# A change to a kernel

A Trainium2 kernel in raw Bass. Each change is traced through the code before it is run; then its result is given, and at the end why.

## The inputs

From the reference program:

~~~python
kernel_name = 'mk_adj_preln_d2_adj_r2_b9e55c'
~~~

The reference program's inputs, by name, type and shape:

~~~text
x: float32 [5120, 64]
adj: float32 [5120, 5120]
L0_gnn_W_u: float32 [64, 64]
L0_gnn_diag_u: float32 [2048]
L0_gnn_par_u: float32 [2]
L0_gnn_W_i: float32 [64, 64]
L0_gnn_diag_i: float32 [3072]
L0_gnn_par_i: float32 [2]
L0_gnn_ln_gamma: float32 [64]
L0_gnn_ln_beta: float32 [64]
L1_gnn_W: float32 [64, 128]
~~~

## The kernel

This version passes the check below. Parts that the changes do not touch are left out, as marked.

~~~python
from contextlib import ExitStack
import concourse.bass as bass
from concourse import mybir
F32 = mybir.dt.float32
ALU = mybir.AluOpType
ACT = mybir.ActivationFunctionType
AX = mybir.AxisListType.X
P = 128
HALF = 64
BLK = 32
EPS = 1e-5
def gnn_kernel(nc, x, adj, w_u, diag_u, par_u, w_i, diag_i, par_i, gamma, beta, w_l1, out):
    N, E = x.shape
    N_USERS = diag_u.shape[0]
    assert E == HALF and w_l1.shape[0] == E
    TILES = N // P
# ... lines 17 to 27 stand in the diff
    QUARTER = N // 4
# ... lines 29 to 37 stand in the diff
        def bank(name):
# ... lines 39 to 74 stand in the diff
        gam = sb("gam", [P, E])
        bet = sb("bet", [P, E])
        s1 = sb("s1", [P, TILES])
# ... lines 78 to 99 stand in the diff
        const_t = sem("const_t")
        cen_ready = sem("cen_ready")
        sq_ready = sem("sq_ready")
        var_ready = sem("var_ready")
        std_ready = sem("std_ready")
        h0_ready = sem("h0_ready")
        h0T_psum = sem("h0T_psum")
        h0T_ready = sem("h0T_ready")
        hw_psum = sem("hw_psum")
# ... lines 109 to 121 stand in the diff
        hstd_ready = sem("hstd_ready")
        hvar_ready = sem("hvar_ready")
        c1_ready = sem("c1_ready")
        c1sq_ready = sem("c1sq_ready")
# ... lines 126 to 136 left out
        out_psum = sem("out_psum")
        o1_ready = sem("o1_ready")
        o2_ready = sem("o2_ready")
        obuf_ready = sem("obuf_ready")
# ... lines 141 to 147 stand in the diff
        def rows(ap, n):
# ... lines 149 to 189 stand in the diff
        def _(pool):
            pool.memset(ident[:, :], 0.0).then_inc(ident_step, 1)
            pool.memset(zero_w[:, :], 0.0).then_inc(zeros_ready, 1)
            pool.memset(hT[:, 0, :], 0.0).then_inc(zeros_ready, 1)
            pool.memset(center[:, :], 0.0).then_inc(ident_step, 1)
            pool.wait_ge(ident_step, 2)
            pool.affine_select(out=ident[:, :], in_=ident[:, :], compare_op=ALU.not_equal, fill=1.0,
                               base=0, pattern=[[-1, P]], channel_multiplier=1).then_inc(ident_step, 1)
            pool.wait_ge(const_full, 16 * 14)
            for k in range(CHUNKS):
                pool.wait_ge(h0_ready, k + 1)
                pool.tensor_tensor(res[:, tiles(k), :], xs[:, tiles(k), :], h0[:, tiles(k), :], ALU.add)\
                    .then_inc(pool_chain, 1)
                pool.wait_ge(pool_chain, k + 1)
                pool.tensor_tensor(res[:, tiles(k), :], res[:, tiles(k), :], rows(bet[:, :], CT), ALU.add)\
                    .then_inc(res_ready, 1)
            pool.wait_ge(f_ready, CHUNKS)
            for u in range(2):
                pool.tensor_copy(stage[:, u, :, :], f_sb[:, Q * u:Q * u + Q, :]).then_inc(stage_ready, 1)
            def store(R, u):
                pool.wait_ge(obuf_ready, R + 1)
                t = slice(Q * R, Q * R + Q) if isinstance(R, int) else bass.ds(R * Q, Q)
                pool.dma_start(out_v[:, t, :], obuf[:, u, :, :]).then_inc(stored[u], 16)
            with pool.Fori(0, GROUPS // 2 - 1) as it:
                for u in range(2):
                    store(it * 2 + u, u)
                    pool.wait_ge(fT_psum, it * 2 + (u + 1))
                    pool.tensor_copy(stage[:, u, :, :], f_sb[:, bass.ds(it * (2 * Q) + (2 + u) * Q, Q), :])\
                        .then_inc(stage_ready, 1)
            for u in range(2):
                store(GROUPS - 2 + u, u)
        @block.tensor
        def _(pe):
            pe.wait_ge(ident_step, 3)
# ... lines 224 to 231 stand in the diff
            pe.transpose(TA[0][:, 128:192], wl_sw[:, :], ident[0:E, 0:E]).then_inc(const_t, 1)
            pe.wait_ge(consts_ready, 1)
            for k in range(CHUNKS):
                pe.wait_ge(h0_ready, k + 1)
                if k:
                    pe.wait_ge(h0T_ready, k)
                for j in range(Q):
                    pair = h0[:, CT * k + 2 * j:CT * k + 2 * j + 2, :].rearrange("p t e -> p (t e)")
                    mm = pe.transpose(TA[0][:, j * P:(j + 1) * P], pair, ident[:, :])
                mm.then_inc(h0T_psum, 1)
                pe.wait_ge(h0T_ready, k + 1)
                if k:
                    pe.wait_ge(e_ready, k)
                w = w_user if CT * k * P < N_USERS else w_item
# ... lines 246 to 308 stand in the diff
                for q in range(Q):
                    mm = pe.matmul(mid[b][:, q * P:(q + 1) * P], hT[:, b, q * P:(q + 1) * P],
                                   center[:, :], start=True, stop=True)
                mm.then_inc(hc_psum, 1)
            def group_out_t(R1, u):
                pe.wait_ge(stage_ready, R1)
                if not (isinstance(R1, int) and R1 == 1):
                    pe.wait_ge(fT_ready, R1 - 1)
                for j in range(2):
                    mm = pe.transpose(TA[0][:, j * P:(j + 1) * P],
                                      stage[:, u, 2 * j:2 * j + 2, :].rearrange("p t e -> p (t e)"),
                                      ident[:, :])
                mm.then_inc(fT_psum, 1)
            def group_out(R1, u):
                pe.wait_ge(fT_ready, R1)
                pe.wait_ge(nT_ready, R1)
                if not (isinstance(R1, int) and R1 == 1):
                    pe.wait_ge(o2_ready, R1 - 1)
                for j in range(2):
                    pe.matmul(TA[1][:, j * P:(j + 1) * P], fT[:, u, j, :], w1T[:, :], start=True, stop=True)
                for q in range(Q):
                    mm = pe.matmul(TA[1][:, (Q + q) * E:(Q + q + 1) * E], nT[:, u, q * P:(q + 1) * P],
                                   w2T[:, :], start=True, stop=True)
                mm.then_inc(out_psum, 1)
            def group_b(R, u, first=False):
                for v in range(UNITS):
                    m = R * UNITS + v
                    pe.wait_ge(unit_t_full, m * 2 + 2)
                    if v == 0 and not first:
                        pe.wait_ge(nT_ready, R - 1)
                    for c in range(UC):
                        a = HALF * (c % 2)
                        mm = pe.matmul(H[u][a:a + HALF, :], f_cols[:, UC * v + c, :],
                                       unit_t[:, (UNITS * u + v) % 2, c, :], start=(v == 0 and c < 2),
                                       stop=(v == UNITS - 1 and c >= UC - 2), skip_group_check=True)
                    mm.then_inc(unit_used, 1)
                    if v == 1:
                        group_out_t(R + 1, u)
                    if v == 3 and not (isinstance(R, int) and R == 0):
                        group_out(R, 1 - u)
            pe.wait_ge(fcols_dve, 1)
            pe.wait_ge(fcols_act, 1)
            group_b(0, 0, first=True)
            group_b(1, 1, first=True)
            with pe.Fori(1, GROUPS // 2) as it:
                group_b(it * 2, 0)
                group_b(it * 2 + 1, 1)
            group_out(GROUPS, 1)
        @block.scalar
        def _(act):
            small = [(diag[0:N_USERS // P, :], diag_u.rearrange("(c p) -> c p", p=P)),
                     (diag[N_USERS // P:TILES, :], diag_i.rearrange("(c p) -> c p", p=P)),
                     (par[:, 0:2], par_u.partition_broadcast(P)), (par[:, 2:4], par_i.partition_broadcast(P)),
                     (gam[:, :], gamma.partition_broadcast(P)), (bet[:, :], beta.partition_broadcast(P)),
                     (w_user[0:E, 0:E], w_u), (w_user[E:P, E:P], w_u),
                     (w_item[0:E, 0:E], w_i), (w_item[E:P, E:P], w_i),
                     (wl[:, 0:E], w_l1[:, 0:E]), (wl[:, E:], w_l1[:, E:]),
                     (wl_sw[:, 0:E], w_l1[:, E:]), (wl_sw[:, E:], w_l1[:, 0:E])]
            assert len(small) == 14
            for dst, src in small:
                act.dma_start(dst, src).then_inc(const_full, 16)
            for k in range(CHUNKS):
                act.wait_ge(cen_ready, k + 1)
                act.activation(sq[:, tiles(k), :], cen[:, tiles(k), :], ACT.Square).then_inc(sq_ready, 1)
                act.wait_ge(var_ready, k + 1)
                act.activation(s2[:, tiles(k)], s1[:, tiles(k)], ACT.Sqrt).then_inc(std_ready, 1)
                act.wait_ge(h0T_psum, k + 1)
# ... lines 376 to 403 stand in the diff
            for b in range(BANKS):
                act.wait_ge(hc_psum, b + 1)
                act.activation(sq[:, tiles(b), :].rearrange("p (h q) e -> p q h e", h=2),
                               mid[b][:, :].rearrange("p (q h e) -> p q h e", q=Q, h=2),
# ... lines 408 to 410 left out
            for b in range(BANKS):
                act.wait_ge(c1_ready, b + 1)
                act.activation(sq[:, tiles(b), :], cen[:, tiles(b), :], ACT.Square).then_inc(c1sq_ready, 1)
            act.wait_ge(c1var_ready, 1)
            act.activation(s2[:, :], s1[:, :], ACT.Sqrt).then_inc(c1std_ready, 1)
            act.wait_ge(f_ready, CHUNKS)
            for g in range(1):
                for q in range(4):
# ... lines 419 to 430 stand in the diff
                        if not first:
                            act.wait_ge(out_psum, R - 1)
                        act.copy(fT[:, u, :, :], TA[0][:, 0:2 * P].rearrange("p (j r) -> p j r", j=2))\
                            .then_inc(fT_ready, 1)
                act.wait_ge(unit_used, R * UNITS + UNITS)
                act.copy(nT[:, u, :], H[u][:, :]).then_inc(nT_ready, 1)
            group_b(0, 0, first=True)
            group_b(1, 1, first=True)
# ... lines 439 to 446 stand in the diff
            def link(ins):
                chain[0] += 1
                ins.then_inc(dve_chain, 1)
                dve.wait_ge(dve_chain, chain[0])
            def inverse(t):
                link(dve.reciprocal(rs[:, t], s2[:, t]))
                link(dve.tensor_tensor(sn[:, t], rs[:, t], rs[:, t], ALU.mult))
                link(dve.tensor_tensor(sn[:, t], sn[:, t], s1[:, t], ALU.mult))
                link(dve.tensor_scalar(sn[:, t], sn[:, t], -0.5, 1.5, ALU.mult, ALU.add))
                link(dve.tensor_tensor(rs[:, t], rs[:, t], sn[:, t], ALU.mult))
            dve.wait_ge(ident_step, 3)
            for a in (0, HALF):
                link(dve.memset(center[a:a + HALF, a:a + HALF], -1.0 / E))
            for w in (w_user, w_item, w1T):
# ... lines 461 to 467 stand in the diff
                link(dve.tensor_copy(w1T[0:E, 0:E], TA[0][0:E, 64:128]))
                link(dve.tensor_copy(w1T[E:P, E:P], TA[0][E:P, 128:192]))
                link(dve.tensor_copy(w2T[0:E, :], TA[0][0:E, 128:192]))
                link(dve.tensor_copy(w2T[E:P, :], TA[0][E:P, 64:128]))
                link(dve.tensor_tensor(parp[:, :], par[:, 0:4:2], par[:, 1:4:2], ALU.mult))
                NU = N_USERS // P
                link(dve.tensor_scalar(scale[:, 0:NU], TA[0][:, 0:NU], parp[:, 0:1], None, ALU.mult))
                dve.tensor_scalar(scale[:, NU:TILES], TA[0][:, NU:TILES], parp[:, 1:2], None, ALU.mult)\
                    .then_inc(consts_ready, 1)
            def normalize(k):
                t = tiles(k)
                dve.wait_ge(x_full[k], 16)
                link(dve.tensor_reduce(s1[:, t], xs[:, t, :], AX, ALU.add))
                link(dve.tensor_scalar(s1[:, t], s1[:, t], 1.0 / E, None, ALU.mult))
                dve.tensor_tensor(cen[:, t, :], xs[:, t, :], both(s1[:, t], CT), ALU.subtract)\
                    .then_inc(cen_ready, 1)
                dve.wait_ge(sq_ready, k + 1)
                link(dve.tensor_reduce(s1[:, t], sq[:, t, :], AX, ALU.add))
                dve.tensor_scalar(s1[:, t], s1[:, t], 1.0 / E, EPS, ALU.mult, ALU.add).then_inc(var_ready, 1)
                dve.wait_ge(std_ready, k + 1)
                inverse(t)
                dve.scalar_tensor_tensor(h0[:, t, :], cen[:, t, :], 0.0, both(rs[:, t], CT), ALU.max,
                                         ALU.mult).then_inc(h0_ready, 1)
            def embed(k):
                t = tiles(k)
                dve.wait_ge(hw_psum, k + 1)
                link(dve.tensor_tensor(e_sb[:, t, :], TA[1][:, :].rearrange("p (t e) -> p t e", t=CT),
                                       both(scale[:, t], CT), ALU.mult))
                dve.tensor_tensor(e_sb[:, t, :], e_sb[:, t, :], h0[:, t, :], ALU.add).then_inc(e_ready, 1)
            for k in range(CHUNKS):
                normalize(k)
                if k == 0:
                    constants()
# ... lines 501 to 534 stand in the diff
                link(dve.tensor_reduce(s1[:, tiles(b)], sq[:, tiles(b), :], AX, ALU.add))
            dve.tensor_scalar(s1[:, :], s1[:, :], 1.0 / E, EPS, ALU.mult, ALU.add).then_inc(hvar_ready, 1)
            dve.wait_ge(hstd_ready, 1)
            inverse(slice(0, TILES))
            dve.wait_ge(res_ready, CHUNKS)
            for b in range(BANKS):
                t = tiles(b)
                for h in range(2):
                    th = slice(CT * b + Q * h, CT * b + Q * h + Q)
                    link(dve.tensor_tensor(cen[:, th, :], mid[b][:, :].rearrange("p (q h e) -> p h q e", q=Q, h=2)[:, h],
                                           both(rs[:, th], Q), ALU.mult))
                link(dve.tensor_tensor(cen[:, t, :], cen[:, t, :], rows(gam[:, :], CT), ALU.mult))
                link(dve.tensor_tensor(xs[:, t, :], cen[:, t, :], res[:, t, :], ALU.add))
                link(dve.tensor_reduce(s1[:, t], xs[:, t, :], AX, ALU.add))
            link(dve.tensor_scalar(s1[:, :], s1[:, :], 1.0 / E, None, ALU.mult))
            for b in range(BANKS):
                t = tiles(b)
                dve.tensor_tensor(cen[:, t, :], xs[:, t, :], both(s1[:, t], CT), ALU.subtract).then_inc(c1_ready, 1)
            for b in range(BANKS):
                t = tiles(b)
                dve.wait_ge(c1sq_ready, b + 1)
                link(dve.tensor_reduce(s1[:, t], sq[:, t, :], AX, ALU.add))
            dve.tensor_scalar(s1[:, :], s1[:, :], 1.0 / E, EPS, ALU.mult, ALU.add).then_inc(c1var_ready, 1)
            dve.wait_ge(c1std_ready, 1)
            inverse(slice(0, TILES))
            for b in range(BANKS):
                t = tiles(b)
                dve.scalar_tensor_tensor(f_sb[:, t, :], cen[:, t, :], 0.0, both(rs[:, t], CT), ALU.max,
                                         ALU.mult).then_inc(f_ready, 1)
            dve.wait_ge(f_ready, CHUNKS)
            for g in range(1, 4):
                for q in range(4):
                    cp = dve.tensor_copy(f_cols[BLK * g:BLK * g + BLK, :, :].rearrange("p (a q) e -> p a q e", q=4)[:, :, q, :],
                                         f_sb[BLK * q:BLK * q + BLK, 10 * g:10 * g + 10, :])
            cp.then_inc(fcols_dve, 1)
            def group_out(R1, R_half, u, first=False):
                cols = TA[1][:, :].rearrange("p (w q e) -> p w q e", q=Q, w=2)
                dve.wait_ge(out_psum, R1)
                if not (isinstance(R1, int) and R1 == 1):
                    dve.wait_ge(obuf_ready, R1 - 1)
                t = slice(Q * R1 - Q, Q * R1) if isinstance(R1, int) else bass.ds(R1 * Q - Q, Q)
                dve.tensor_tensor(o1[:, :, :], cols[:, 1, :, :], both(rdeg[:, t], Q), ALU.mult)\
                    .then_inc(o1_ready, 1)
                dve.tensor_tensor(o2[:, :, :], cols[:, 0, :, :], xs[:, t, :], ALU.add).then_inc(o2_ready, 1)
                dve.wait_ge(o1_ready, R1)
                dve.wait_ge(o2_ready, R1)
                if not first:
                    dve.wait_ge(stored[u], R_half * 16)
# ... lines 583 to 591 stand in the diff
            units_ahead(2, 0, 192)
            group_out(2, 0, 1, first=True)
            with dve.Fori(1, GROUPS // 2 - 1) as it:
                units_ahead(it * 2 + 1, 1, it * 128 + 128)
                group_out(it * 2 + 1, it, 0)
                units_ahead(it * 2 + 2, 0, it * 128 + 192)
                group_out(it * 2 + 2, it, 1)
            units_ahead(GROUPS - 1, 1, 64 * GROUPS, n=UNITS - 2)
            group_out(GROUPS - 1, GROUPS // 2 - 1, 0)
            group_out(GROUPS, GROUPS // 2 - 1, 1)
_INS = ['x', 'adj', 'L0_gnn_W_u', 'L0_gnn_diag_u', 'L0_gnn_par_u', 'L0_gnn_W_i', 'L0_gnn_diag_i',
        'L0_gnn_par_i', 'L0_gnn_ln_gamma', 'L0_gnn_ln_beta', 'L1_gnn_W']
_OUTS = [((5120, 64), 'float32')]
def kernel(**inputs):
# ... lines 606 to 611 left out
    for name in _INS:
        a = _np.ascontiguousarray(inputs[name])
        arrays[f"in_{name}_dram"] = a
        args.append(nc.dram_tensor(f"in_{name}_dram", a.shape, _mybir.dt.from_np(a.dtype), kind="ExternalInput").ap())
    for i, (shape, dtype) in enumerate(_OUTS):
        dt = _mybir.dt.from_np(_np.dtype(dtype))
        args.append(nc.dram_tensor(f"out_{i}_dram", shape, dt, kind="ExternalOutput").ap())
# ... lines 619 to 622 left out
~~~

## The check

Each version is built for the chip and then run in the instruction-level simulator with its race detector on. The run must end, and the outputs must be finite and agree with the reference within bounds. A version can fail by a data race, a semaphore race, a deadlock, NaN or inf, wrong values, a read of memory that it has not written, or a refusal by the build. The simulator fills memory that was never written with NaN and refuses most reads of bytes that still belong to an earlier tile.

## Change 1, to the kernel above

~~~diff
--- before.py
+++ after.py
@@ -17,11 +17,11 @@
     Q = 4
     GW = Q * P
     GROUPS = N // GW
-    CW = 256
+    CW = 512
     CC = CW // P
-    PANELS = N // CW
-    NAT = 2 * GROUPS
-    AT = 4
+    SW = CW // 4
+    SUPER = N // (2 * CW)
+    TURNS = GROUPS * CC + 1
     BANKS = GROUPS // 2
     CHUNKS = TILES // 8
     CT = 8
@@ -29,9 +29,7 @@
     UW = 256
     UNITS = QUARTER // UW
     UC = UW // BLK
-    IN_RING = NAT // Q
-    ALL_UNITS = GROUPS * UNITS
-    assert PANELS % 2 == 0 and UNITS == IN_RING and N_USERS % (CT * P) == 0
+    assert CC == Q and UNITS * 2 == GROUPS and CW == 2 * UW and N_USERS % (CT * P) == 0
     with ExitStack() as ctx:
         def sb(name, shape):
             return ctx.enter_context(nc.sbuf_tensor(name, shape, F32))
@@ -39,36 +37,41 @@
             return ctx.enter_context(nc.psum_tensor(name, [P, 512], F32))
         def sem(name):
             return ctx.enter_context(nc.semaphore(name))
-        nat = sb("nat", [P, NAT, Q, CW])
-        unit_in = nat[:, :, :, :].rearrange("p (s a) q c -> p s (a q c)", s=IN_RING).rearrange(
+        turned = sb("turned", [P, GROUPS, Q, CW])
+        striped = sb("striped", [P, 2, Q, CW])
+        unit_in = turned[:, :, :, :].rearrange("p (s a) q c -> p s (a q c)", s=UNITS).rearrange(
             "p s (b c) -> p s b c", c=UW)
+        last_in = striped[:, :, :, :].rearrange("p a q c -> p (a q c)").rearrange(
+            "p (b c) -> p b c", c=UW)
         unit_t = sb("unit_t", [P, 2, UC, GW])
-        at = unit_t[:, 0, :, :].rearrange("p (s c) r -> p s c r", s=AT)
+        turned_t = unit_t[:, 0, :, :].rearrange("p (s c) r -> p s c r", s=2)
+        strip_t = unit_t[:, 1, :, :].rearrange("p (s c) r -> p s c r", s=2)
+        work = sb("work", [P, 3 * TILES * E])
+        cen, sq, h0 = (work[:, i * TILES * E:(i + 1) * TILES * E].rearrange("p (t e) -> p t e", e=E)
+                       for i in range(3))
+        f_cols = h0
+        strip_in = work[:, 0:2 * GW // BLK * SW].rearrange("p (s b c) -> p s b c", s=2, c=SW)
         xs = sb("xs", [P, TILES, E])
-        h0 = sb("h0", [P, TILES, E])
-        f_cols = h0
         res = sb("res", [P, TILES, E])
         e_sb = sb("e_sb", [P, TILES, E])
         f_sb = e_sb
-        cen = sb("cen", [P, TILES, E])
-        sq = sb("sq", [P, TILES, E])
         hT = sb("hT", [P, BANKS, GW])
-        degp = sb("degp", [P, PANELS, TILES])
+        junk = hT[:, 1:5, :]
+        degp = sb("degp", [P, 2 * SUPER, TILES])
         rdeg = sb("rdeg", [P, TILES])
-        h0T = sb("h0T", [P, Q, P])
+        h0T = unit_t[:, 0, 0, :].rearrange("p (j r) -> p j r", j=Q)
+        w_user = unit_t[:, 0, 1, 0:P]
+        w_item = unit_t[:, 0, 1, P:2 * P]
+        wl = unit_t[0:E, 0, 2, 0:2 * E]
+        wl_sw = unit_t[0:E, 0, 2, 2 * E:4 * E]
+        diag = unit_t[0:TILES, 0, 3, 0:P]
         tT = sb("tT", [P, CW])
-        t_sb = sb("t_sb", [P, 2, CC, E])
+        t_sb = sb("t_sb", [P, CC, 2, E])
         ident = sb("ident", [P, P])
-        fold = sb("fold", [P, E])
         center = sb("center", [P, P])
         zero_w = sb("zero_w", [P, E])
-        w_user = sb("w_user", [P, P])
-        w_item = sb("w_item", [P, P])
-        wl = sb("wl", [E, 2 * E])
-        wl_sw = sb("wl_sw", [E, 2 * E])
         w1T = sb("w1T", [P, P])
         w2T = sb("w2T", [P, E])
-        diag = sb("diag", [TILES, P])
         par = sb("par", [P, 4])
         parp = sb("parp", [P, 2])
         scale = sb("scale", [P, TILES])
@@ -78,22 +81,31 @@
         s2 = sb("s2", [P, TILES])
         rs = sb("rs", [P, TILES])
         sn = sb("sn", [P, TILES])
-        stage = sb("stage", [P, 2, Q, E])
-        fT = sb("fT", [P, 2, 2, P])
-        nT = sb("nT", [P, 2, GW])
-        o1 = sb("o1", [P, Q, E])
-        o2 = sb("o2", [P, Q, E])
-        obuf = sb("obuf", [P, 2, Q, E])
+        after = 0
+        def place(n):
+            nonlocal after
+            after += n
+            assert after <= 2 * TILES * E
+            return work[:, after - n:after]
+        stage = place(2 * Q * E).rearrange("p (u q e) -> p u q e", u=2, q=Q)
+        fT = place(2 * 2 * P).rearrange("p (u j r) -> p u j r", u=2, j=2)
+        nT = place(2 * GW).rearrange("p (u r) -> p u r", u=2)
+        o1 = place(Q * E).rearrange("p (q e) -> p q e", q=Q)
+        o2 = place(Q * E).rearrange("p (q e) -> p q e", q=Q)
+        obuf = place(2 * Q * E).rearrange("p (u q e) -> p u q e", u=2, q=Q)
         H = [bank(f"H{b}") for b in range(BANKS)]
         TT = bank("TT")
         TA = [bank("TA0"), bank("TA1")]
-        FIN = TT[:, CW:CW + CC * E].rearrange("p (c e) -> p c e", c=CC)
         x_full = [sem(f"x_full{c}") for c in range(CHUNKS)]
         const_full = sem("const_full")
-        nat_full = [sem(f"nat_full{s}") for s in range(NAT)]
-        unit_full = [sem(f"unit_full{s}") for s in range(IN_RING)]
+        turned_full = [sem(f"turned_full{R}") for R in range(GROUPS)]
+        striped_full = [sem(f"striped_full{k}") for k in range(2)]
+        strip_full = [sem(f"strip_full{k}") for k in range(2)]
+        last_full = sem("last_full")
+        unit_full = [sem(f"unit_full{s}") for s in range(UNITS)]
         ident_step = sem("ident_step")
         zeros_ready = sem("zeros_ready")
+        zeros_used = sem("zeros_used")
         consts_ready = sem("consts_ready")
         dve_chain = sem("dve_chain")
         pool_chain = sem("pool_chain")
@@ -109,13 +121,16 @@
         e_ready = sem("e_ready")
         res_ready = sem("res_ready")
         blocks_t = sem("blocks_t")
-        at_full = sem("at_full")
-        group_added = sem("group_added")
-        tT_psum = sem("tT_psum")
+        t_psum = sem("t_psum")
+        turn_full = sem("turn_full")
+        turned_used = sem("turned_used")
+        strip_t_full = sem("strip_t_full")
+        strip_used = sem("strip_used")
+        shared = sem("shared")
         tT_ready = sem("tT_ready")
-        t_psum = sem("t_psum")
-        t_ready = sem("t_ready")
-        deg_added = sem("deg_added")
+        deg_turned = sem("deg_turned")
+        deg_striped = sem("deg_striped")
+        sum_ready = sem("sum_ready")
         hT_ready = sem("hT_ready")
         hc_psum = sem("hc_psum")
         hsq_ready = sem("hsq_ready")
@@ -141,7 +156,7 @@
         stored = [sem("stored0"), sem("stored1")]
         x_v = x.rearrange("(c p) e -> p c e", p=P)
         a_panel = adj.rearrange("(r q p) c -> r p q c", q=Q, p=P)
-        a_unit = adj.rearrange("(b k) c -> k b c", k=BLK)
+        a_strip = adj.rearrange("(b k) c -> k b c", k=BLK)
         out_v = out.rearrange("(c p) e -> p c e", p=P)
         def both(ap, n):
             return ap.unsqueeze(2).to_broadcast([P, n, E])
@@ -149,41 +164,84 @@
             return ap.unsqueeze(1).to_broadcast([P, n, E])
         def tiles(k):
             return slice(CT * k, CT * k + CT)
-        def slot(J_parity, R):
-            return J_parity * GROUPS + R
-        def unit_dma(eng, g, m_ring, col, blocks):
-            return eng.dma_start(unit_in[BLK * g:BLK * g + BLK, m_ring, :, :],
-                                 a_unit[:, blocks, bass.ds(col + g * QUARTER, UW)])
+        def strips(eng, g, dst, col, quarter, blocks):
+            w = dst.shape[2]
+            cols = slice(col + g * quarter, col + g * quarter + w) if isinstance(col, int) \
+                else bass.ds(col + g * quarter, w)
+            return eng.dma_start(dst[BLK * g:BLK * g + BLK, :, :], a_strip[:, blocks, cols])
+        def group_blocks(R):
+            n = GW // BLK
+            return slice(n * R, n * R + n) if isinstance(R, int) else bass.ds(R * n, n)
+        def turn(R, c):
+            return R * CC + c + (1 if R or c >= 2 else 0)
         block = ctx.enter_context(nc.Block())
         @block.sync
         def _(sp):
             for k in range(CHUNKS):
                 sp.dma_start(xs[:, tiles(k), :], x_v[:, tiles(k), :]).then_inc(x_full[k], 16)
-            for J in range(2):
+            def load_turned(R, col):
+                sp.dma_start(turned[:, R, :, :], a_panel[R][:, :, col]).then_inc(turned_full[R], 16)
+            def load_striped(R, col):
+                sp.dma_start(striped[:, R % 2, :, :], a_panel[R][:, :, col]).then_inc(striped_full[R % 2], 16)
+            order = [2, 3, 5, 6, 7, 8, 9, 10, 10, 10]
+            for R in range(GROUPS):
+                for r in range(order[R - 1] if R else 0, order[R] if R else 1):
+                    if r < GROUPS:
+                        load_turned(r, slice(0, CW))
+                if R >= 2:
+                    sp.wait_ge(shared, Q * (R - 1))
+                    sp.wait_ge(deg_striped, Q * (R - 1))
+                load_striped(R, slice(CW, 2 * CW))
+                if R == 6:
+                    sp.wait_ge(h0_ready, CHUNKS)
+                    for g in range(2):
+                        strips(sp, g, strip_in[:, 0, :, :], CW, SW, group_blocks(0)).then_inc(strip_full[0], 16)
+            with sp.Fori(0, SUPER - 1) as i:
                 for R in range(GROUPS):
-                    sp.dma_start(nat[:, slot(J, R), :, :],
-                                 a_panel[R][:, :, J * CW:(J + 1) * CW]).then_inc(nat_full[slot(J, R)], 16)
-            with sp.Fori(0, (PANELS - 2) // 2) as it:
-                for u in range(2):
-                    for R in range(GROUPS):
-                        used = sp.snap(it * (2 * GROUPS * CC) + (u * GROUPS + R + 1) * CC)
-                        sp.wait_ge(blocks_t, used)
-                        sp.wait_ge(deg_added, used)
-                        sp.dma_start(nat[:, slot(u, R), :, :],
-                                     a_panel[R][:, :, bass.ds(it * (2 * CW) + (2 + u) * CW, CW)])\
-                            .then_inc(nat_full[slot(u, R)], 16)
-            for m in range(IN_RING):
-                last = (PANELS - 2) * GROUPS + Q * m + Q - 1
-                sp.wait_ge(blocks_t, CC * (last + 1))
-                sp.wait_ge(deg_added, CC * (last + 1))
-                for g in range(2):
-                    unit_dma(sp, g, m, m * UW, slice(0, GW // BLK)).then_inc(unit_full[m], 16)
-            with sp.Fori(1, GROUPS) as R:
-                for v in range(UNITS):
+                    before = sp.snap(i * TILES + Q * (GROUPS + R - 1))
+                    col = sp.snap(i * (2 * CW) + 3 * CW)
+                    sp.wait_ge(shared, before)
+                    sp.wait_ge(deg_striped, before)
+                    load_striped(R, bass.ds(col, CW))
+                    read = sp.snap(i * TILES + Q * (R + 1))
+                    col = sp.snap(i * (2 * CW) + 2 * CW)
+                    sp.wait_ge(blocks_t, read)
+                    sp.wait_ge(deg_turned, read)
+                    load_turned(R, bass.ds(col, CW))
+                    free = sp.snap(i * GROUPS + R)
+                    cols = [sp.snap(i * (2 * CW) + ((CW if R < GROUPS - 1 else 3 * CW) + g * SW)) for g in range(2)]
+                    sp.wait_ge(strip_t_full, free)
+                    for g in range(2):
+                        strips(sp, g, strip_in[:, (R + 1) % 2, :, :], cols[g], 0, group_blocks((R + 1) % GROUPS))\
+                            .then_inc(strip_full[(R + 1) % 2], 16)
+            sp.wait_ge(shared, SUPER * TILES)
+            sp.wait_ge(deg_striped, SUPER * TILES)
+            sp.wait_ge(deg_turned, SUPER * TILES)
+            for R in range(GROUPS):
+                if R < GROUPS - 1:
+                    sp.wait_ge(strip_t_full, (SUPER - 1) * GROUPS + R)
+                    for g in range(2):
+                        strips(sp, g, strip_in[:, (R + 1) % 2, :, :], (2 * SUPER - 1) * CW, SW,
+                               group_blocks(R + 1)).then_inc(strip_full[(R + 1) % 2], 16)
+                if R == 0:
+                    for g in range(2):
+                        strips(sp, g, last_in, (UNITS - 1) * UW, QUARTER, group_blocks(GROUPS - 1))\
+                            .then_inc(last_full, 16)
+                if R % 2:
+                    m = R // 2
+                    sp.wait_ge(blocks_t, (SUPER - 1) * TILES + Q * (R + 1))
+                    for g in range(2):
+                        strips(sp, g, unit_in[:, m, :, :], m * UW, QUARTER, group_blocks(0))\
+                            .then_inc(unit_full[m], 16)
+            def load_units(R, n=UNITS):
+                for v in range(n):
                     sp.wait_ge(unit_t_full, R * (2 * UNITS) + (2 * (v + 1) - 2 * UNITS))
                     for g in range(2):
-                        unit_dma(sp, g, v, v * UW, bass.ds(R * (GW // BLK), GW // BLK))\
+                        strips(sp, g, unit_in[:, v, :, :], v * UW, QUARTER, group_blocks(R))\
                             .then_inc(unit_full[v], 16)
+            with sp.Fori(1, GROUPS - 1) as R:
+                load_units(R)
+            load_units(GROUPS - 1, UNITS - 1)
             for s in range(2):
                 sp.wait_ge(stored[s], 16 * (GROUPS // 2))
         @block.gpsimd
@@ -224,8 +282,9 @@
             pe.wait_ge(zeros_ready, 2)
             for R in range(GROUPS):
                 a = HALF * (R % 2)
-                pe.matmul(H[R // 2][a:a + HALF, :], zero_w[:, :], hT[:, 0, :], start=True, stop=False,
-                          skip_group_check=True)
+                mm = pe.matmul(H[R // 2][a:a + HALF, :], zero_w[:, :], hT[:, 0, :], start=True, stop=False,
+                               skip_group_check=True)
+            mm.then_inc(zeros_used, 1)
             pe.wait_ge(const_full, 16 * 14)
             pe.transpose(TA[0][:, 0:TILES], diag[:, :], ident[0:TILES, 0:TILES])
             pe.transpose(TA[0][:, 64:128], wl[:, :], ident[0:E, 0:E])
@@ -246,63 +305,92 @@
                 for j in range(Q):
                     mm = pe.matmul(TA[1][:, j * P:(j + 1) * P], h0T[:, j, :], w[:, :], start=True, stop=True)
                 mm.then_inc(hw_psum, 1)
-            def transposes(n, parity, R):
+            def share_turned(R, q):
+                return pe.matmul(TT[0:HALF, :], e_sb[:, Q * R + q, :], turned[:, R, q, :],
+                                 start=(R == 0 and q == 0), stop=(R == GROUPS - 1 and q == Q - 1),
+                                 skip_group_check=True)
+            def share_striped(R, q):
+                return pe.matmul(TT[HALF:P, :], e_sb[:, Q * R + q, :], striped[:, R % 2, q, :],
+                                 start=(R == 0 and q == 0), stop=(R == GROUPS - 1 and q == Q - 1),
+                                 skip_group_check=True)
+            def wait_loads(i1, R):
+                pe.wait_ge(turned_full[R], i1 * 16)
+                pe.wait_ge(striped_full[R % 2], (i1 - 1) * (16 * UNITS) + (16 * (R // 2) + 16))
+            def share(i1, R):
+                wait_loads(i1, R)
+                for q in range(Q):
+                    share_turned(R, q)
+                    mm = share_striped(R, q)
+                mm.then_inc(shared, Q)
+            def turn_blocks(i, R, c):
+                k = turn(R, c)
+                if k >= 2:
+                    pe.wait_ge(turn_full, i * TURNS + (k - 1))
+                elif not (isinstance(i, int) and i == 0):
+                    pe.wait_ge(turn_full, i * TURNS)
+                for q in range(Q):
+                    mm = pe.transpose(TA[k % 2][:, q * P:(q + 1) * P],
+                                      turned[:, R, q, c * P:(c + 1) * P], ident[:, :])
+                mm.then_inc(blocks_t, 1)
+            def add_turned(R, c):
+                a = HALF * (R % 2)
+                mm = pe.matmul(H[R // 2][a:a + HALF, :], t_sb[:, c, 0, :], turned_t[:, R % 2, c, :],
+                               start=False, stop=False, skip_group_check=True)
+                if c == CC - 1:
+                    mm.then_inc(turned_used, 1)
+            def add_strip(R, c, last):
+                a = HALF * (R % 2)
+                mm = pe.matmul(H[R // 2][a:a + HALF, :], t_sb[:, c, 1, :], strip_t[:, R % 2, c, :],
+                               start=False, stop=last and c == CC - 1, skip_group_check=True)
+                if c == CC - 1:
+                    mm.then_inc(sum_ready if last and R == GROUPS - 1 else strip_used, 1)
+            def superpanel(i, last=False):
+                for R in range(GROUPS):
+                    turn_blocks(i, R, 0)
+                    turn_blocks(i, R, 1)
+                    if R == 0:
+                        pe.wait_ge(tT_ready, i * 2 + 2)
+                        pe.wait_ge(turn_full, i * TURNS + 1)
+                        for c in range(CC):
+                            mm = pe.transpose(TA[0][:, c * P:(c + 1) * P], tT[:, c * P:(c + 1) * P],
+                                              ident[:, :])
+                        mm.then_inc(t_psum, 1)
+                    else:
+                        pe.wait_ge(turn_full, i * TURNS + (turn(R - 1, CC - 1) + 1))
+                        if R > 1:
+                            pe.wait_ge(strip_t_full, i * GROUPS + (R - 1))
+                        for c in range(CC):
+                            add_turned(R - 1, c)
+                            if R > 1:
+                                add_strip(R - 2, c, last)
+                    turn_blocks(i, R, 2)
+                    turn_blocks(i, R, 3)
+                    if R and not last:
+                        share(i + 2, R - 1)
+                pe.wait_ge(turn_full, i * TURNS + TURNS)
+                pe.wait_ge(strip_t_full, i * GROUPS + (GROUPS - 1))
                 for c in range(CC):
-                    if not (isinstance(n, int) and n == 0):
-                        pe.wait_ge(at_full, (n - 1) * CC + (c + 1))
+                    add_turned(GROUPS - 1, c)
+                    add_strip(GROUPS - 2, c, last)
+                pe.wait_ge(strip_t_full, i * GROUPS + GROUPS)
+                if last:
+                    for c in range(CC):
+                        add_strip(GROUPS - 1, c, last)
+                else:
+                    wait_loads(i + 2, GROUPS - 1)
+                    for c in range(CC):
+                        add_strip(GROUPS - 1, c, last)
+                        share_turned(GROUPS - 1, c)
                     for q in range(Q):
-                        mm = pe.transpose(TA[c][:, q * P:(q + 1) * P],
-                                          nat[:, slot(parity, R), q, c * P:(c + 1) * P], ident[:, :])
-                    mm.then_inc(blocks_t, 1)
-            def add_group(n, J1, parity, R, last=False):
-                pe.wait_ge(at_full, n * CC + CC)
-                pe.wait_ge(t_ready, J1)
-                a = HALF * (R % 2)
-                for c in range(CC):
-                    mm = pe.matmul(H[R // 2][a:a + HALF, :], t_sb[:, parity, c, :],
-                                   at[:, (GROUPS * parity + R) % AT, c, :], start=False,
-                                   stop=last and c == CC - 1, skip_group_check=True)
-                mm.then_inc(group_added, 1)
-            def panel(J, parity, loads, first=False, last=False):
-                for R in range(GROUPS):
-                    n = J * GROUPS + R
-                    transposes(n, parity, R)
-                    if R >= 2:
-                        add_group(n - 2, J + 1, parity, R - 2, last)
-                    elif not first:
-                        add_group(n - 2, J, 1 - parity, GROUPS + R - 2)
-                    if R == 0:
-                        pe.wait_ge(tT_ready, J + 1)
-                        for c in range(CC):
-                            mm = pe.matmul(FIN[:, c, :], tT[:, c * P:(c + 1) * P], fold[:, :],
-                                           start=True, stop=True)
-                        mm.then_inc(t_psum, 1)
-                    if not last:
-                        if R == 1:
-                            pe.wait_ge(t_ready, J + 1)
-                        for r in ([R - 1] if R else []) + ([R] if R == GROUPS - 1 else []):
-                            share(loads, 1 - parity, r)
-                if last:
-                    for R in (GROUPS - 2, GROUPS - 1):
-                        add_group(J * GROUPS + R, J + 1, parity, R, last)
-            def share(loads, parity, R):
-                pe.wait_ge(nat_full[slot(parity, R)], loads)
-                for q in range(Q):
-                    a = HALF * (q % 2)
-                    mm = pe.matmul(TT[a:a + HALF, 0:CW], e_sb[:, Q * R + q, :],
-                                   nat[:, slot(parity, R), q, :], start=(R == 0 and q < 2),
-                                   stop=(R == GROUPS - 1 and q >= Q - 2), skip_group_check=True)
-                if R == GROUPS - 1:
-                    mm.then_inc(tT_psum, 1)
+                        mm = share_striped(GROUPS - 1, q)
+                    mm.then_inc(shared, Q)
             for R in range(GROUPS):
                 if R % 2 == 0:
                     pe.wait_ge(e_ready, R // 2 + 1)
-                share(16, 0, R)
-            panel(0, 0, 16, first=True)
-            with pe.Fori(0, (PANELS - 2) // 2) as it:
-                panel(it * 2 + 1, 1, it * 16 + 32)
-                panel(it * 2 + 2, 0, it * 16 + 32)
-            panel(PANELS - 1, 1, 0, last=True)
+                share(1, R)
+            with pe.Fori(0, SUPER - 1) as i:
+                superpanel(i)
+            superpanel(SUPER - 1, last=True)
             mid = [TA[0], TA[1], TT, H[0], H[1]]
             for b in range(BANKS):
                 pe.wait_ge(hT_ready, b + 1)
@@ -376,28 +464,74 @@
                 if k:
                     act.wait_ge(hw_psum, k)
                 act.copy(h0T[:, :, :], TA[0][:, :].rearrange("p (j r) -> p j r", j=Q)).then_inc(h0T_ready, 1)
-            def to_sbuf(n, k, early=False):
-                for c in range(CC):
-                    act.wait_ge(blocks_t, n * CC + (c + 1))
-                    if c == 0 and not early:
-                        act.wait_ge(group_added, n - (AT - 1))
-                    act.copy(at[:, k, c, :], TA[c][:, :]).then_inc(at_full, 1)
+            def degrees(i2, R, q0, n, first=False):
+                for q in range(q0, q0 + n):
+                    if not first or R:
+                        act.wait_ge(deg_striped, Q * R + q - (Q - 1) if first else i2 * (TILES // 2) + (Q * R + q - (Q - 1)))
+                    place = degp[:, i2 + 1, Q * R + q:Q * R + q + 1] if isinstance(i2, int) else \
+                        degp[:, bass.ds(i2 + 1, 1), Q * R + q:Q * R + q + 1].rearrange("p a b -> p (a b)")
+                    act.activation(junk[:, q, :], striped[:, R % 2, q, :], ACT.Copy, accum_out=place)                        .then_inc(deg_striped, 1)
+            def to_sbuf(i, R, c):
+                k = turn(R, c)
+                act.wait_ge(blocks_t, i * TILES + (CC * R + c + 1))
+                if c == 0:
+                    if R >= 2:
+                        act.wait_ge(turned_used, i * GROUPS + (R - 1))
+                    elif not (isinstance(i, int) and i == 0):
+                        act.wait_ge(turned_used, i * GROUPS)
+                act.copy(turned_t[:, R % 2, c, :], TA[k % 2][:, :]).then_inc(turn_full, 1)
+            def superpanel(i, last=False):
+                act.wait_ge(shared, i * TILES + TILES)
+                act.copy(tT[0:HALF, :], TT[0:HALF, :]).then_inc(tT_ready, 1)
+                act.copy(tT[HALF:P, :].rearrange("p (c g k) -> p g c k", g=4, c=CC),
+                         TT[HALF:P, :].rearrange("p (g c k) -> p g c k", g=4, c=CC)).then_inc(tT_ready, 1)
+                for R in range(GROUPS):
+                    to_sbuf(i, R, 0)
+                    to_sbuf(i, R, 1)
+                    if R == 0:
+                        act.wait_ge(t_psum, i + 1)
+                        act.copy(t_sb[:, :, :, :], TA[0][:, :].rearrange("p (c w e) -> p c w e", c=CC, w=2))\
+                            .then_inc(turn_full, 1)
+                    elif not last:
+                        act.wait_ge(striped_full[(R - 1) % 2], i * (16 * UNITS) + (16 * UNITS + 16 * ((R - 1) // 2) + 16))
+                        degrees(i * 2 + 2, R - 1, 0, 2)
+                    to_sbuf(i, R, 2)
+                    to_sbuf(i, R, 3)
+                    if R and not last:
+                        degrees(i * 2 + 2, R - 1, 2, 2)
+                    if not (last and R == GROUPS - 1):
+                        act.wait_ge(strip_t_full, i * GROUPS + R)
+                        for g in range(2, 4):
+                            strips(act, g, strip_in[:, (R + 1) % 2, :, :],
+                                   i * (2 * CW) + (CW if R < GROUPS - 1 else 3 * CW), SW,
+                                   group_blocks((R + 1) % GROUPS)).then_inc(strip_full[(R + 1) % 2], 16)
+                    if last and R == 0:
+                        act.wait_ge(shared, SUPER * TILES)
+                        act.wait_ge(deg_striped, SUPER * TILES)
+                        for g in range(2, 4):
+                            strips(act, g, last_in, (UNITS - 1) * UW, QUARTER, group_blocks(GROUPS - 1))\
+                                .then_inc(last_full, 16)
+                    if last and R % 2:
+                        act.wait_ge(blocks_t, i * TILES + CC * (R + 1))
+                        act.wait_ge(deg_turned, SUPER * TILES)
+                        for g in range(2, 4):
+                            strips(act, g, unit_in[:, R // 2, :, :], R // 2 * UW, QUARTER, group_blocks(0))\
+                                .then_inc(unit_full[R // 2], 16)
+                if not last:
+                    act.wait_ge(striped_full[(GROUPS - 1) % 2], i * (16 * UNITS) + 2 * 16 * UNITS)
+                    degrees(i * 2 + 2, GROUPS - 1, 0, Q)
+            act.wait_ge(zeros_used, 1)
             for R in range(GROUPS):
-                to_sbuf(R, R % AT, early=R < AT)
-            with act.Fori(0, (PANELS - 2) // 2) as it:
-                for n in range(GROUPS, 3 * GROUPS):
-                    to_sbuf(it * (2 * GROUPS) + n, n % AT)
-            base = (PANELS - 1) * GROUPS
-            load_after = {0: [0], 1: [1], 3: [2], 7: [3], 9: [4]}
-            for R in range(GROUPS):
-                to_sbuf(base + R, (base + R) % AT)
-                for m in load_after.get(R, []):
-                    last = (PANELS - 2) * GROUPS + Q * m + Q - 1
-                    act.wait_ge(blocks_t, CC * (last + 1))
-                    act.wait_ge(deg_added, CC * (last + 1))
+                act.wait_ge(striped_full[R % 2], 16 * (R // 2) + 16)
+                degrees(0, R, 0, Q, first=True)
+                if R == 6:
+                    act.wait_ge(h0_ready, CHUNKS)
                     for g in range(2, 4):
-                        unit_dma(act, g, m, m * UW, slice(0, GW // BLK)).then_inc(unit_full[m], 16)
-            act.wait_ge(group_added, PANELS * GROUPS)
+                        strips(act, g, strip_in[:, 0, :, :], CW, SW, group_blocks(0)).then_inc(strip_full[0], 16)
+            with act.Fori(0, SUPER - 1) as i:
+                superpanel(i)
+            superpanel(SUPER - 1, last=True)
+            act.wait_ge(sum_ready, 1)
             for b in range(BANKS):
                 act.copy(hT[:, b, :], H[b][:, :]).then_inc(hT_ready, 1)
             mid = [TA[0], TA[1], TT, H[0], H[1]]
@@ -419,12 +553,12 @@
                     cp = act.copy(f_cols[BLK * g:BLK * g + BLK, :, :].rearrange("p (a q) e -> p a q e", q=4)[:, :, q, :],
                                   f_sb[BLK * q:BLK * q + BLK, 10 * g:10 * g + 10, :])
             cp.then_inc(fcols_act, 1)
-            def group_b(R, u, loads=True, first=False, last=False):
+            def group_b(R, u, loads=UNITS, first=False):
                 for v in range(UNITS):
-                    if loads:
+                    if v < loads:
                         act.wait_ge(unit_t_full, R * (2 * UNITS) + 2 * (v + 1))
                         for g in range(2, 4):
-                            unit_dma(act, g, v, v * UW, bass.ds(R * (GW // BLK) + GW // BLK, GW // BLK))\
+                            strips(act, g, unit_in[:, v, :, :], v * UW, QUARTER, group_blocks(R + 1))\
                                 .then_inc(unit_full[v], 16)
                     if v == 2:
                         act.wait_ge(fT_psum, R + 1)
@@ -439,8 +573,8 @@
             with act.Fori(1, GROUPS // 2 - 1) as it:
                 group_b(it * 2, 0)
                 group_b(it * 2 + 1, 1)
-            group_b(GROUPS - 2, 0)
-            group_b(GROUPS - 1, 1, loads=False)
+            group_b(GROUPS - 2, 0, loads=UNITS - 1)
+            group_b(GROUPS - 1, 1, loads=0)
         @block.vector
         def _(dve):
             chain = [0]
@@ -461,7 +595,6 @@
                 dve.memset(w[0:E, E:P], 0.0)
                 link(dve.memset(w[E:P, 0:E], 0.0))
             link(dve.tensor_tensor(center[:, :], center[:, :], ident[:, :], ALU.add))
-            link(dve.tensor_tensor(fold[:, :], ident[:, 0:E], ident[:, E:P], ALU.add))
             def constants():
                 dve.wait_ge(const_t, 1)
                 dve.wait_ge(const_full, 16 * 14)
@@ -501,34 +634,46 @@
                 else:
                     embed(k - 1)
             embed(CHUNKS - 1)
-            def panel(J, parity, loads):
-                dve.wait_ge(tT_psum, J + 1)
-                dve.tensor_copy(tT[:, :], TT[:, 0:CW]).then_inc(tT_ready, 1)
-                dve.wait_ge(t_psum, J + 1)
-                dve.tensor_copy(t_sb[:, parity, :, :], FIN).then_inc(t_ready, 1)
+            def degrees(i2, i1, R):
+                dve.wait_ge(turned_full[R], i1 * 16)
+                place = degp[:, i2, Q * R:Q * R + Q] if isinstance(i2, int) else \
+                    degp[:, bass.ds(i2, 1), Q * R:Q * R + Q].rearrange("p j q -> p (j q)")
+                dve.tensor_reduce(place, turned[:, R, :, :], AX, ALU.add).then_inc(deg_turned, Q)
+            def superpanel(i, last=False):
                 for R in range(GROUPS):
-                    dve.wait_ge(nat_full[slot(parity, R)], loads)
-                    dve.tensor_reduce(degp[:, J, Q * R:Q * R + Q] if isinstance(J, int) else
-                                      degp[:, bass.ds(J, 1), Q * R:Q * R + Q].rearrange("p j q -> p (j q)"),
-                                      nat[:, slot(parity, R), :, :], AX, ALU.add).then_inc(deg_added, CC)
-            with dve.Fori(0, PANELS // 2) as it:
-                for u in range(2):
-                    panel(it * 2 + u, u, it * 16 + 16)
-            def transpose_unit(ring, k):
+                    dve.wait_ge(strip_full[R % 2], i * (64 * UNITS) + (64 * (R // 2) + 64))
+                    if R >= 2:
+                        dve.wait_ge(strip_used, i * GROUPS + (R - 1))
+                    elif not (isinstance(i, int) and i == 0):
+                        dve.wait_ge(strip_used, i * GROUPS)
+                    dve.transpose(strip_t[:, R % 2, :, :].rearrange("p c (b k) -> p b c k", k=BLK),
+                                  strip_in[:, R % 2, :, :].rearrange("p b (c k) -> p b c k", k=BLK))\
+                        .then_inc(strip_t_full, 1)
+                    if R and not last:
+                        degrees(i * 2 + 2, i + 2, R - 1)
+                if not last:
+                    degrees(i * 2 + 2, i + 2, GROUPS - 1)
+            for R in range(GROUPS):
+                degrees(0, 1, R)
+            with dve.Fori(0, SUPER - 1) as i:
+                superpanel(i)
+            superpanel(SUPER - 1, last=True)
+            def transpose_unit(src, k):
                 for half in range(2):
                     b = slice(half * (GW // BLK // 2), (half + 1) * (GW // BLK // 2))
                     r = slice(half * (GW // 2), (half + 1) * (GW // 2))
                     dve.transpose(unit_t[:, k, :, r].rearrange("p c (b k) -> p b c k", k=BLK),
-                                  unit_in[:, ring, b, :].rearrange("p b (c k) -> p b c k", k=BLK))\
+                                  src[:, b, :].rearrange("p b (c k) -> p b c k", k=BLK))\
                         .then_inc(unit_t_full, 1)
-            dve.wait_ge(deg_added, CC * PANELS * GROUPS)
+            dve.wait_ge(deg_turned, SUPER * TILES)
+            dve.wait_ge(deg_striped, SUPER * TILES)
             link(dve.tensor_reduce(rdeg[:, :], degp[:, :, :].rearrange("p j c -> p c j"), AX, ALU.add))
             link(dve.tensor_scalar(rdeg[:, :], rdeg[:, :], 1.0, None, ALU.add))
             link(dve.reciprocal(rdeg[:, :], rdeg[:, :]))
-            dve.wait_ge(group_added, PANELS * GROUPS)
+            dve.wait_ge(sum_ready, 1)
             for m in range(2):
                 dve.wait_ge(unit_full[m], 64)
-                transpose_unit(m, m)
+                transpose_unit(unit_in[:, m, :, :], m)
             mid = [TA[0], TA[1], TT, H[0], H[1]]
             for b in range(BANKS):
                 dve.wait_ge(hsq_ready, b + 1)
@@ -583,9 +728,13 @@
                 dve.tensor_tensor(obuf[:, u, :, :], o1[:, :, :], o2[:, :, :], ALU.add).then_inc(obuf_ready, 1)
             def units_ahead(R, u, loads, n=UNITS):
                 for w in range(2, 2 + n):
-                    dve.wait_ge(unit_full[w % UNITS], loads + w // UNITS * 64)
+                    if n < UNITS and w == UNITS - 1:
+                        dve.wait_ge(last_full, 64)
+                    else:
+                        dve.wait_ge(unit_full[w % UNITS], loads + w // UNITS * 64)
                     dve.wait_ge(unit_used, R * UNITS + (w - 1))
-                    transpose_unit(w % UNITS, (UNITS * u + w) % 2)
+                    src = last_in if n < UNITS and w == UNITS - 1 else unit_in[:, w % UNITS, :, :]
+                    transpose_unit(src, (UNITS * u + w) % 2)
             units_ahead(0, 0, 64)
             units_ahead(1, 1, 128)
             group_out(1, 0, 0, first=True)
~~~

### Trace

1. Hunks in order.
- Constants: CW 256→512, so CC=4, SW=128, SUPER=5, TURNS=41; with N=5120, GROUPS=10, UNITS=5, TILES=40, BANKS=5.
- Buffers: `nat` becomes `turned` plus `striped`; `cen`, `sq`, `h0`, `strip_in`, `stage`, `fT`, `nT`, `o1`, `o2`, `obuf` share `work`; `h0T` and the weights go into `unit_t` slot 0; `junk` is `hT[:, 1:5]`.
- Semaphores: new load, `shared`, `turn_full`, `strip_*`, `deg_*`, `sum_ready`, `zeros_used`.
- sync: new load schedule. tensor: share/turn/add on TT, TA, H. scalar: striped degrees, turn copies, DMAs. vector: turned degrees, strip transposes, `last_in`.

2. SBUF space, bytes per partition: `turned` 81920, `striped` 16384, `unit_t` 32768, `work` 30720, `xs`+`res`+`e_sb` 30720, `hT` 10240: 202752. `degp` 1600, `rdeg` 160, `tT` 2048, `t_sb` 2048: 208608. `ident`, `center`, `zero_w`, `w1T`, `w2T`: 2048, giving 210656. `par`, `parp`, `scale`, `gam`, `bet`, four statistics: 1336, giving 211992. The Trainium skill's SBUF page leaves about 208 KiB = 212992. It fits by about 800, enough for rounding of the small tensors.

3. View shapes. `turned_t` splits 8×512 into 2×4×512. `strip_in` is 2·16·128 = 4096 of 7680 words, covering `cen` (0–2560) and part of `sq` (2560–5120), not `h0`. `last_in` is 4096 = 16×256. `place` sums 512+512+1024+256+256+512 = 3072 ≤ 5120.

4. Does the first strip load overwrite live `cen`/`sq`? Both queues run `wait_ge(h0_ready, CHUNKS)` first. The fifth `h0` op is the last reader of `cen`, and the last `sq` reduce is linked before it. `embed` reads only `h0`. Safe; slot 1 is loaded later on those same queues.

5. Weights in `unit_t` slot 0 against `turned_t`. The first `turned_t` write follows `act.wait_ge(shared, i * TILES + TILES)`, an increment from matmuls behind every read of `h0T`, `w_user` and `w_item`; matmuls complete in program order. `diag` and `wl` were consumed before `const_t`.

6. `striped` ring. Prologue R=2 waits `shared` ≥4 and `deg_striped` ≥4, that is, group 0 read by both readers. In the loop, R=0 waits 40i+36 (group 8), R=1 40i+40 (group 9), R=9 40i+72 (group 7 of the next panel). The PE wait `(i1 - 1) * 80 + 16*(R//2) + 16` matches five loads per slot and panel; scalar's `i*80 + 80 + 16*((R-1)//2) + 16` agrees. No two loads of one slot are in flight.
The `order` list gives groups 0,1 / 2 / 3,4 / 5 / 6 / 7 / 8 / 9: all ten `turned` loads.

7. `turned` reload: `blocks_t` ≥ 40i+4(R+1) and `deg_turned` the same. The shares of that panel precede its transposes on the PE, so all readers are covered.

8. Turn numbering. R=0 gives 0, 1, then t as 2, then 3, 4; R=1 starts at 5; R=9 ends at 40. For k≥2 the wait is 41i+k−1, exactly k−2 drained from the same bank. Is the odd TURNS a hazard, since turn 40 and the next turn 0 both use TA[0]? The k=0 wait is 41i, so every earlier turn is drained. The t transpose waits 41i+1, clearing turn 0. At i=0 the earlier users of TA are closed by `e_ready` and `h0T_ready`.

9. `turned_t` slots: R≥2 waits `turned_used` ≥10i+R−1, group R−2; R=0 and 1 wait 10i. PE step R−1 adds R−2 before needing anything of step R, so there is no cycle. `t_sb` is now single: its rewrite waits `t_psum` ≥ i+1, which the PE emits behind all adds of the earlier panel. `tT` is rewritten after the preceding `t_psum` wait.

10. TT: `share(i+2, 0)` restarts with `start` at PE step 1, after `tT_ready` ≥ 2i+2 at step 0, both scalar copies. The two halves are quadrants 0–1 and 2–3, so each start clears only its own bits. H halves likewise; the zero matmuls clear each half once.

11. Strip layout. Partition (g,k), block b holds A[32b+k, col+128g+j]. The 32×32 transposes give column 128g+32c+k at partition (g,k), chunk c. The scalar copy moves TT's (g c k) to tT's (c g k), so chunk c has the same partition order. `(c w e)` puts turned at w=0 and striped at w=1, as the adds read.

12. Strip counts. Strip R+1 is loaded after `strip_t_full` ≥10i+R, when strip R−1 has left that slot; four DMAs give 64, and vector waits 320i+64(R//2)+64. R=9 loads column 1024i+1536, the next striped panel; the tail uses 9·512, matching i=3. `strip_t` reuse waits `strip_used` ≥10i+R−1, and PE step R adds R−2 with only `strip_t_full` ≥ R−1 needed.

13. Deadlock, middle trip i=1, R=5. PE shares group 4 after its turns of group 5. Sync loaded striped 4 after `shared` for group 2, and turned 4 after the turns of group 4. Scalar's degrees of group 4 need that same striped load. Vector transposes strip 5 after the add of strip 3 at PE step 5, then reduces turned 4. Each wait points earlier. At the end, PE's loads of group 9 need `shared` 40i+72, emitted at step 8, so it proceeds.

14. Degrees. Vector writes even rows 0..8, scalar odd rows 1..9 of `degp`; both reach 200. `junk` plane q waits the previous write of the plane: 4R+q−3 in total. `accum_out` is an accumulator output, which the Trainium skill's ScalarE page allows. `junk` avoids `hT[:, 0]`, the zero matmul operand, and `zeros_used` orders it besides.

15. Tail and unit phase. `last_in` loads after `shared` and `deg_striped` ≥200 on both queues. `unit_in` m covers turned 2m, 2m+1; loads wait `blocks_t` ≥160+4(2m+2) and `deg_turned` ≥200. `unit_t` is rewritten after `sum_ready`, the last add. Groups 1–8 load five units, group 9 four (`load_units(GROUPS - 1, UNITS - 1)`, `loads=UNITS - 1`); `units_ahead(9, n=3)` takes w=2,3 from the ring and 4 from `last_in`.

16. `stage`, `fT`, `nT`, `o1`, `o2` over `cen`, `obuf` over `sq`: pool, scalar and vector all wait `f_ready` ≥5, after the last `cen` read, and `sq` was consumed earlier. `f_cols` over `h0` follows `res_ready`.

17. Builder side: sync now snaps about seventy values in one loop body. Whether registers are reused is not shown; this remains a small risk. The removed `fold`, `FIN`, `at` have no remaining printed reader.

18. Weighing: no fault found. The riskiest access is the shared `TA[0]` at the panel wrap, closed by `pe.wait_ge(turn_full, i * TURNS)`, with strip loads over `cen`/`sq` closed by `h0_ready`. The forecast is that the version passes.

Verdict before the run: it passes the check (chance of passing: 85 in 100).

### Result

The version deadlocked.

~~~text
DeadlockException: Deadlock detected!
simulate(): machine quiescent with 7 timeline(s) still parked — deadlock:
  Core 0: PE waits for SP, SP waits for PE.
  The program has branches, so an instruction said to be still to come may never run.
  Core 0: PE is stuck at I-721 (EventSemaphore, just before kernel.py:309): turned_full1 (Sem107) is 0 and must be >= 16. SP I-152 (DMACopy, kernel.py:183) would add 16, but comes 42 instructions after I-68, where SP is stuck.
  Core 0: SP is stuck at I-68 (EventSemaphore, just before kernel.py:185): shared (Sem149) is 4 and must be >= 8. PE I-729 (Matmult, kernel.py:313) would add 4, but comes 8 instructions after I-721, where PE is stuck; 18 more instructions would add to it.
  Core 0: ACT is stuck at I-2068 (EventSemaphore, just before kernel.py:473): striped_full1 (Sem117) is 16 and must be >= 32. SP I-69 (DMACopy, kernel.py:185) would add 16, but comes 1 instruction after I-68, where SP is stuck; 8 more instructions would add to it.
  Core 0: PL is stuck at I-575 (TensorCopy, kernel.py:266): f_ready (Sem163) is 0 and must be >= 5. DVE I-3790 (TensorScalarPtr, kernel.py:707) would add 1, but comes 159 instructions after I-3460, where DVE is stuck; 4 more instructions would add to it.
  Core 0: DVE is stuck at I-3460 (EventSemaphore, just before kernel.py:641): turned_full1 (Sem107) is 0 and must be >= 16. SP I-152 (DMACopy, kernel.py:183) would add 16, but comes 42 instructions after I-68, where SP is stuck.
~~~

## Trying a fix

PE and DVE wait for `turned_full1` at 16 and find 0; the only increment named, SP I-152, lies beyond the wait at I-68 where SP is stuck. In the prologue, `order[R] if R else 1` makes R=0 load only group 0, while R=1 starts at `order[0]`, which is 2. Group 1 is therefore never loaded there, contrary to what step 6 recounts. `share(1, 0)` leaves `shared` at 4, and `share(1, 1)` waits for group 1. SP at R=3 needs `shared` 8 before another striped load, so the circle closes; ACT and PL wait behind it. The change's new load schedule set this off. The repair must load group 1 before that wait. Ending each range at `order[R]` makes consecutive ranges meet and keeps the schedule; no other printed range has the gap.

~~~diff
--- before.py
+++ after.py
@@ -186,5 +186,5 @@
             order = [2, 3, 5, 6, 7, 8, 9, 10, 10, 10]
             for R in range(GROUPS):
-                for r in range(order[R - 1] if R else 0, order[R] if R else 1):
+                for r in range(order[R - 1] if R else 0, order[R]):
                     if r < GROUPS:
                         load_turned(r, slice(0, CW))
~~~

The ranges now give groups 0 and 1, then 2, 3 and 4, and 5 through 9, each once, so every `turned_full` reaches 16 and group 1 lets `shared` reach 8. No buffer or wait is added, and the slot of group 1 is empty at that time. The remaining risk is a second fault in the panel loop or unit phase, which the run never reached; recounting their semaphores shows none, so a pass is likely. Chance of passing: 89 in 100.

The patched version passed the check.

The run confirms that closing the gap at group 1 ends the deadlock and that no further fault shows in the simulator; the patched version was not run on a chip. The patch cures the fault: it issues the missing load and touches no wait, semaphore or check. It gives up no overlap and no part of the change. The code shows no other place to mend.

## Why change 1 failed

The rule comes from the code and the message: a wait can pass only if an increment that satisfies it is issued outside what waits on it. Before the change, `for J in range(2)` over `for R in range(GROUPS)` loaded every slot of `nat` before any wait of sync. A chip would hang too: the Trainium skill's page on debugging hangs lists unsatisfiable semaphore waits as a cause.

The trace in hindsight. Step 6 went wrong. It claimed "The `order` list gives groups 0,1 / 2 / 3,4 / 5 / 6 / 7 / 8 / 9: all ten `turned` loads." That reads only the list and skips the conditional `if R else 1` on the upper bound. Evaluating the two ranges for R=0 and R=1 gives {0} and {2}, which shows the gap at once. It was assumed that consecutive ranges meet.

Step 13 tested deadlock only inside the loop, at i=1, R=5 and at the end of a panel, where the ring was taken as primed. Its statement that each wait points earlier holds for the trip it names, but the same test was not made on the prologue, where it fails. Step 17 raised a register risk that did not decide anything: the build succeeded. The counts for `shared` and `striped_full` in step 6 stand. Step 18's claim of no fault falls with step 6; the patched version differs in that one bound and passes.

To carry over. When the first loads of a set of slots come from ranges whose bounds change from trip to trip, write out each trip's range, check that together the ranges name every slot, and match every slot's first wait to a load that can be issued without that wait having passed.
